# A change to a kernel

A Trainium2 kernel in raw Bass. Each change is traced through the code before it is run; then its result is given, and at the end why.

## The inputs

From the reference program:

~~~python
kernel_name = 'mk_decoder_postln_d2_seqx_r8_2ffb65'
~~~

The reference program's inputs, by name, type and shape:

~~~text
x: float32 [2, 256, 512]
ctx_4096: float32 [2, 512, 512]
mask_1x1xSxS2_ff0: float32 [1, 1, 256, 512]
L0_attn_wq: float32 [4096, 512]
L0_attn_wk: float32 [1024, 512]
L0_attn_wv: float32 [1024, 512]
L0_attn_wo: float32 [512, 4096]
L0_xattn_x1_scale: float32 [1]
L0_xattn_x1_zp: float32 [1]
L0_xattn_x2_scale: float32 [1]
L0_xattn_x2_zp: float32 [1]
L0_ffn_W_res: float32 [16, 512]
L0_ffn_W_pre: float32 [4, 512]
L0_ffn_W_post: float32 [4, 512]
L0_ffn_H_res_base: float32 [4, 4]
L0_ffn_H_pre_base: float32 [4]
L0_ffn_H_post_base: float32 [4]
L0_ffn_gate: float32 [1]
L0_ffn_W_branch: float32 [128, 128]
L1_attn_Wq: float32 [4096, 512]
L1_attn_Wk: float32 [1024, 512]
L1_attn_Wv: float32 [1024, 512]
L1_attn_Wo: float32 [512, 4096]
L1_attn_Wg: float32 [4096, 512]
L1_attn_Win: float32 [32, 512]
L1_attn_dt_bias: float32 [32]
L1_attn_A_log_bias: float32 [32]
L1_attn_gnorm_w: float32 [128]
L1_xattn_Wq: float32 [4096, 512]
L1_xattn_Wk: float32 [1024, 512]
L1_xattn_Wv: float32 [1024, 512]
L1_xattn_Wo: float32 [512, 4096]
L1_xattn_q_norm_w: float32 [128]
L1_xattn_k_norm_w: float32 [128]
L1_ffn_weight: float32 [512, 512]
L1_ffn_bias: float32 [512]
L1_ffn_lora_A: float32 [3, 16, 512]
L1_ffn_lora_B: float32 [3, 512, 16]
L1_ffn_lora_start_indices: int32 [4]
~~~

## The kernel

This version passes the check below. Parts that the changes do not touch are left out, as marked.

~~~python
from contextlib import ExitStack
import math
import concourse.bass as bass
from concourse import mybir
F32 = mybir.dt.float32
F32R = mybir.dt.float32r
BF16 = mybir.dt.bfloat16
I32 = mybir.dt.int32
ALU = mybir.AluOpType
ACT = mybir.ActivationFunctionType
AX = mybir.AxisListType
P = 128
B, L, D = 2, 256, 512
T = B * L
NT = T // P
KC = D // P
C = 512
CT = C // P
HD = 128
NG, GH = 8, 4
# ... lines 21 to 27 left out
STREAMS = 4
LORA, RANK = 3, 16
ROUND = 12582912.0
def decoder_kernel(nc, a, out):
    sems = {}
    with ExitStack() as ctx:
        address = {}
        def sb(name, shape, dt=F32):
            address[name] = -(-nc.sbuf_base // 32) * 32
            return ctx.enter_context(nc.sbuf_tensor(name, shape, dt))
        def over(name, shape, host, skip=0):
            return nc.alloc_sbuf_tensor_at(name, shape, F32R, offset=address[host] + skip)
        def sem(name):
            if name not in sems:
                sems[name] = ctx.enter_context(nc.semaphore(name))
            return sems[name]
        def due(value):
            return not isinstance(value, int) or value > 0
        x = sb("x", [P, NT, D])
        xT = sb("xT", [P, KC, T])
        wq = [sb(f"wq{i}", [P, KC, GH * HD]) for i in range(2)]
        wkv = [sb(f"wkv{i}", [P, KC, 2 * HD]) for i in range(2)]
        wo = [sb(f"wo{i}", [P, GH, D]) for i in range(2)]
        wg = [sb(f"wg{i}", [P, KC, GH * HD]) for i in range(2)]
        qT = [sb(f"qT{i}", [P, GH, T]) for i in range(2)]
        kT = [sb(f"kT{i}", [P, B * C]) for i in range(2)]
        v = [sb(f"v{i}", [P, B * CT, HD]) for i in range(2)]
        attT = [sb(f"attT{i}", [P, GH, T]) for i in range(2)]
# ... lines 56 to 60 left out
        identb = sb("identb", [P, P], BF16)
# ... lines 62 to 71 left out
        bank = [ctx.enter_context(nc.psum_tensor(f"bank{i}", [P, 512], F32)) for i in range(8)]
# ... lines 73 to 88 left out
        cols = sb("cols", [P, 10, NG * GH])
# ... lines 90 to 93 left out
        ones = sb("ones", [P, P])
        dvec = sb("dvec", [P, 4])
        yss = [sb(f"yss{i}", [P, 3, GH]) for i in range(2)]
        amask = sb("amask", [P, 2, C])
# ... lines 98 to 101 left out
        low = sb("low", [64, T])
# ... lines 103 to 107 left out
        def groups(engine, body, count=NG):
            for g in range(2):
                body(g, g)
            with engine.Fori(1, count // 2) as i:
                for p in range(2):
                    body(2 * i + p, p)
        def piped_groups(engine, body):
            for g in range(2):
                body(g, g, False)
            with engine.Fori(1, NG // 2 - 1) as i:
                for p in range(2):
                    body(2 * i + p, p, False)
            for g in range(NG - 2, NG):
                body(g, g % 2, g == NG - 1)
        def rope_psum_copies(eng, l, g, j, src):
# ... lines 123 to 127 left out
            eng.activation(tmp[2 + j % 2][64:128, :], src[0:64, :], ACT.Copy).then_inc(sem(f"{l}_unproj"), 1)
        def rope_sin_part(eng, l, g, j):
            eng.wait_ge(sem(f"{l}_unproj"), 5 * g + j + 1)
            if due(5 * g + j - 1):
                eng.wait_ge(sem(f"{l}_rope"), 5 * g + j - 1)
            eng.tensor_tensor(halves(tmp[4 + j % 2]), halves(tmp[2 + j % 2]), per_batch(sin),
                              ALU.mult).then_inc(sem(f"{l}_sinp"), 1)
# ... lines 135 to 144 left out
        def per_batch(t):
            return t[:, :].unsqueeze(1).broadcast_to([P, B, L])
        def product(eng, dst, lhs, rhs, start, stop):
            (a_high, a_low), (b_high, b_low) = lhs, rhs
# ... lines 149 to 154 stand in the diff
            if done:
                last.then_inc(sem(done), 1)
        def out_mm(eng, l, p, dst, t, heads, cnt=None):
            for h in heads:
                last = eng.matmul(dst[:, :], attT[p][:, h, t * P:(t + 1) * P], wo[p][:, h, :],
                                  start=(h == 0), stop=(h == GH - 1))
            if heads[-1] == GH - 1:
                last.then_inc(sem(f"{l}_out"), 1)
        def residual_add(eng, l, g, t, src):
            eng.wait_ge(sem(f"{l}_out"), 4 * g + t + 1)
# ... lines 165 to 167 left out
        OUT_BANKS = [3, 4, 1, 0]
        def load_group(sp, l, g, p, extra=(), before=()):
            for name, per in before:
                sp.wait_ge(sem(name), per * (NG - 1 + g))
            for name, dst, src, used, per in (("wkv", wkv, a[f"{l}_wkv"], "kvdone", 1),
                                              ("wq", wq, a[f"{l}_wq"], "proj", 5), *extra,
                                              ("wo", wo, a[f"{l}_wo"], "out", 4)):
                if due(per * (g - 1)):
# ... lines 176 to 190 stand in the diff
                    for c in range(KC):
                        last = pe.matmul(bank[2][:, t * P:(t + 1) * P], xT[:, c, t * P:(t + 1) * P],
# ... lines 193 to 205 stand in the diff
                    if due(8 * g + s - 1):
                        pe.wait_ge(sem("l0_scaled"), 8 * g + s - 1)
                    pe.wait_ge(sem("l0_rope"), 5 * g + 2 + h)
                    k0 = kT[p][:, b * L:b * L + P]
# ... lines 210 to 217 left out
                def turn_probs(s):
# ... lines 219 to 223 left out
                    for at in (0, P, 2 * P):
                        done = pe.transpose(dst[:, at:at + P], src[:, at:at + P], ident[:, :])
                    done.then_inc(sem("l0_turn"), 1)
                def values(s):
                    h, b = s // B, s % B
                    dst = bank[7 if s % 2 == 0 else 2]
# ... lines 230 to 236 stand in the diff
                    pe.matmul(dst[:, P:L], v[p][:, 2 * b + 1, :], pt[:, L:L + P], start=False, stop=True,
                              skip_group_check=True).then_inc(sem("l0_value"), 1)
                def pair(step, h):
                    step(B * h)
                    step(B * h + 1)
# ... lines 242 to 263 left out
                pair(values, 2)
# ... lines 265 to 282 stand in the diff
                query(0, 0, h)
            piped_groups(nc.tensor, body)
        def l0_scalar(act):
# ... lines 286 to 291 left out
            def body(g, p, last):
                def exps(s):
# ... lines 294 to 296 left out
                    for n, (at, to) in enumerate(((0, P), (P, 3 * P))):
                        done = act.activation(prob[s % 2][:, 0, at:to], logit[s % 2][:, 0, at:to], ACT.Exp,
                                              bias=rmax[s % 2][:, n:n + 1],
                                              accum_out=rsum[s % 2][:, n:n + 1])
                    done.then_inc(sem("l0_exp"), 1)
                def turned(s):
# ... lines 303 to 305 left out
                    act.activation(probT[s % 2][:, :, :].rearrange("p a b -> p (a b)")[:, 0:3 * P],
                                   bank[5 + s % 2][:, 0:3 * P], ACT.Copy).then_inc(sem("l0_turned"), 1)
# ... lines 308 to 314 stand in the diff
                    step(B * h + 1)
                n = None if last else g + 1
                pair(exps, 0)
                if not last:
                    rope_psum_copies(act, "l0", n, 0, bank[0])
                pair(turned, 0)
# ... lines 321 to 328 stand in the diff
                if not last:
                    rope_psum_copies(act, "l0", n, 1, bank[1])
                pair(headed, 1)
# ... lines 332 to 335 left out
                if not last:
                    rope_psum_copies(act, "l0", n, 3, bank[1])
                pair(headed, 2)
                if not last:
# ... lines 340 to 355 stand in the diff
                    dve.wait_ge(sem("l0_score"), 8 * g + s + 1)
# ... lines 357 to 361 left out
                    for n, (at, to) in enumerate(((0, P), (P, 3 * P))):
                        done = dve.tensor_reduce(rmax[s % 2][:, n:n + 1], logit[s % 2][:, 0, at:to], AX.X,
                                                 ALU.max, negate=True)
                    done.then_inc(sem("l0_max"), 1)
                def normalise(s):
# ... lines 367 to 369 left out
                    for n, (at, to) in enumerate(((0, P), (P, 3 * P))):
# ... lines 371 to 376 stand in the diff
                n = None if last else g + 1
                pair(maxima, 0)
                pair(normalise, 0)
                pair(maxima, 1)
                if not last:
                    if due(8 * (n - 1)):
# ... lines 383 to 398 stand in the diff
                if isinstance(g, int) and g == 1:
# ... lines 400 to 405 stand in the diff
            piped_groups(nc.vector, body)
        TURN_BANKS = [5, 6, 7, 2]
        def ln_vector(dve, n, after=None):
# ... lines 409 to 418 left out
            for t in range(NT):
                dve.tensor_scalar(x[:, t, :], x[:, t, :], mv[:, t, 0:1], lnr[:, 1, t:t + 1],
                                  ALU.subtract, ALU.mult).then_inc(sem("ln_x"), 1)
# ... lines 422 to 432 left out
        def ln_split(dve, n):
            for t in range(NT):
                dve.wait_ge(sem("ln_xT"), NT * n + t + 1)
                cols = slice(t * P, (t + 1) * P)
                dve.tensor_tensor(xT_low[:, :, cols],
                                  bank[TURN_BANKS[t]][:, :].rearrange("p (c t) -> p c t", c=KC),
                                  xT_high[:, :, cols].bitcast(F32), ALU.subtract).then_inc(sem("xT_low"), 1)
        def ln_scalar(act, n, high=None):
# ... lines 441 to 446 left out
        def fake_quant(eng, t, k, done, seen=0):
            s, z, r = quant[:, 2 * k:2 * k + 1], quant[:, 2 * k + 1:2 * k + 2], quant[:, 4 + k:5 + k]
            src, dst = t if isinstance(t, tuple) else (t, t)
            for n, (a0, a1, o0, o1) in enumerate(((r, z, ALU.mult, ALU.add), (0.0, 255.0, ALU.max, ALU.min),
                                                  (ROUND, ROUND, ALU.add, ALU.subtract),
                                                  (z, s, ALU.subtract, ALU.mult))):
                if n:
                    if due(seen + n):
                        eng.wait_ge(sem(done), seen + n)
                eng.tensor_scalar(dst, src if n == 0 else dst, a0, a1, o0, o1).then_inc(sem(done), 1)
        def cross_vector(dve):
            q1 = attT[0]
            for t in range(NT):
                dve.wait_ge(sem("ln_xT"), t + 1)
                cols = slice(t * P, (t + 1) * P)
# ... lines 462 to 466 left out
        def cross_tensor(pe):
            q1 = attT[0]
            pe.wait_ge(sem("quant_c"), B * CT)
# ... lines 470 to 508 left out
        def mix_vector(dve):
# ... lines 510 to 578 left out
            for t in range(NT):
# ... lines 580 to 582 left out
                at = [0] * STREAMS
                for j in range(STREAMS):
# ... lines 585 to 591 left out
                    for i in range(STREAMS):
                        acci = acc[:, i * P:(i + 1) * P]
                        h = hres[:, t, i * 4 + j:i * 4 + j + 1]
                        if due(at[i]):
                            dve.wait_ge(sem("mixed"), at[i])
# ... lines 597 to 604 left out
        def sink_rounds(eng, who, r0, n, h4=None, over_rows=None, over_cols=None):
            for k in range(n):
                for side in range(2):
                    half_step = 2 * (r0 + k) + side
                    factor = zsm[:, 4 + side, :]
                    if who == "pool":
# ... lines 611 to 616 left out
                        else:
                            eng.tensor_tensor(fac[:, side, :], factor, ones[:, 0:16], ALU.mult).then_inc(sem("gathered"), 1)
# ... lines 619 to 663 left out
        def decay(b, blk):
            flat = probT[b][:, :, :].rearrange("p a b -> p (a b)")
# ... lines 666 to 672 stand in the diff
            last.then_inc(sem("dt"), 1)
            pe.wait_ge(sem("dt_vector"), 4)
            for n in range(10):
                src, at = ((row(6), n * P), (row(5), (n - 4) * P), (row(7), (n - 8) * L))[(n >= 4) + (n >= 8)]
# ... lines 677 to 683 stand in the diff
            act.wait_ge(sem("dt_vector"), 2)
# ... lines 685 to 717 left out
        def l1_load_rows(sp, g, p):
            for b in range(B):
# ... lines 720 to 722 left out
                sp.dma_start(grow(b, p), src.unsqueeze(0).broadcast_to([P, GH, L])).then_inc(sem(f"l1_rows{b}{p}"), 16)
        def l1_tensor(pe):
            def body(g, p):
                turn = 8 * (g - p) + 16
# ... lines 727 to 747 left out
                def outputs(b):
                    pe.wait_ge(sem("l1_v"), g + 1)
                    for c in range(2):
                        n = 2 * b + c
                        pe.wait_ge(sem("l1_w"), 6 * g + 3 * b + (1 if c == 0 else 3))
                        if due(4 * g + n - 1):
                            pe.wait_ge(sem("l1_z"), 4 * g + n - 1)
                        for h in range(GH):
                            hs = slice(h * P, (h + 1) * P)
                            last = pe.matmul(bank[6 + c][:, hs], decay(b, c)[:, hs], v[p][:, 2 * b, :],
                                             start=True, stop=(c == 0))
                            if c:
                                last = pe.matmul(bank[6 + c][:, hs], decay(b, 2)[:, hs], v[p][:, 2 * b + 1, :],
                                                 start=False, stop=True)
                        last.then_inc(sem("l1_y"), 1)
# ... lines 763 to 814 left out
        def l1_scalar(act):
            def body(g, p):
# ... lines 817 to 824 left out
                def sigmoid(t):
# ... lines 826 to 829 left out
                    at = 3 * (4 * g + t)
# ... lines 831 to 873 left out
        def l1_gpsimd(pool):
            def body(g, p):
                for j in range(5):
                    rope_sin_part(pool, "l1", g, j)
                for t in range(NT):
                    pool.wait_ge(sem("l1_sig"), 3 * (4 * g + t + 1))
                    pool.tensor_tensor(q2[:, 4 * p + t, :], q2[:, 4 * p + t, :], sig[t % 2][:, :],
                                       ALU.mult).then_inc(sem("l1_sil"), 1)
                for n in range(NT):
                    pool.wait_ge(sem("l1_ymean"), 4 * g + n + 1)
                    if due(4 * g + n - 1):
                        pool.wait_ge(sem("l1_z"), 4 * g + n - 1)
                    pool.tensor_tensor(yss[n % 2][:, 2, :], yss[n % 2][:, 1, :], half[:, :], ALU.pow)\
                        .then_inc(sem("l1_yrms"), 1)
            groups(nc.gpsimd, body)
        def l1_vector(dve):
            def body(g, p):
# ... lines 891 to 932 left out
                dve.tensor_copy(gc[p][:, :, :], cols[:, :, bass.ds(GH * g, GH)]).then_inc(sem("l1_gc"), 1)
# ... lines 934 to 982 left out
        def kv_tensor(pe):
            def body(g, p):
                pe.wait_ge(sem(f"kv_w{p}"), 8 * (g - p) + 16)
                weights = kT[p][:, :].rearrange("p (c n) -> p c n", c=KC)
                for n in range(4):
                    if due(4 * g + n - 1):
                        pe.wait_ge(sem("kv_copied"), 4 * g + n - 1)
                    for i in range(2):
                        t = 2 * n + i
                        for c in range(KC):
                            last = pe.matmul(bank[KV_BANKS[n % 2]][:, i * 256:(i + 1) * 256],
                                             wg[t // CT][:, c, t % CT * P:(t % CT + 1) * P], weights[:, c, :],
                                             start=(c == 0), stop=(c == KC - 1))
                    last.then_inc(sem("kv_proj"), 1)
            for b in range(B):
                pe.wait_ge(sem(f"ld_ctxT{b}"), 16)
            groups(nc.tensor, body)
        def kv_copy(act, unit):
# ... lines 1001 to 1006 left out
            for dst, at in ((logit, 0), (prob, HD)):
                last = act.activation(flat(dst[p])[:, n * 256:(n + 1) * 256].rearrange("p (t c) -> p t c", t=2),
                                      src[:, :, at:at + HD], ACT.Copy)
# ... lines 1010 to 1021 stand in the diff
            def source(name):
                return a[name][bass.ds(g, 1)]
            if first:
                sp.wait_ge(sem("l1_rope"), 5 * NG)
                sp.wait_ge(sem("l1_out"), 4 * (NG - 1 + g))
# ... lines 1027 to 1032 left out
            if due(4 * (g - 1)):
                sp.wait_ge(sem("x_proj"), 4 * (g - 1))
# ... lines 1035 to 1039 left out
            if due(4 * (g - 1)):
                sp.wait_ge(sem("x_out"), 4 * (g - 1))
# ... lines 1042 to 1054 stand in the diff
                    if due(4 * (n - 2) + 3 + h):
                        pe.wait_ge(sem("x_added"), 4 * (n - 2) + 3 + h)
# ... lines 1057 to 1067 stand in the diff
                    last = pe.matmul(bank[(h + 1) % 2][:, t:t + 1], tmp[2 + h % 2][:, t * P:(t + 1) * P],
                                     ones[:, 0:1], start=True, stop=True)
# ... lines 1070 to 1078 left out
            def body(g, p, last_group):
                n, turn = g + 1, 8 * (g - p) + 16
# ... lines 1081 to 1096 left out
                def turn_probs(s):
                    pe.wait_ge(sem("x_norm"), 8 * g + s + 1)
                    for half_ in range(2):
                        if due(16 * g + 2 * (s - 1) + half_ + 1):
                            pe.wait_ge(sem("x_turned"), 16 * g + 2 * (s - 1) + half_ + 1)
                        for kt in range(2):
                            for c in range(2):
                                last = pe.transpose(bank[5 + half_][:, kt * L + c * P:kt * L + (c + 1) * P],
                                                    prob[s % 2][:, c, (2 * half_ + kt) * P:(2 * half_ + kt + 1) * P],
                                                    ident[:, :])
# ... lines 1107 to 1114 stand in the diff
                        last = pe.matmul(bank[VALUE_BANKS[s % 2]][:, 0:L], v[p][:, b * CT + kt, :],
                                         probT[s % 2][:, kt, :], start=(kt == 0), stop=(kt == CT - 1))
# ... lines 1117 to 1125 left out
                pe.wait_ge(sem(f"x_values{p}"), turn)
# ... lines 1127 to 1134 left out
                ahead(query, 3)
                turn_probs(7)
# ... lines 1137 to 1165 stand in the diff
            turn_keys(0, 0)
            piped_groups(nc.tensor, body)
        VALUE_BANKS = [2, 7]
        def x_scalar(act):
# ... lines 1170 to 1177 left out
            def query(n, p, h):
                act.wait_ge(sem("x_proj"), 4 * n + h + 1)
# ... lines 1180 to 1185 left out
                act.activation(qT[p][:, h, :], bank[(h + 1) % 2][:, :], ACT.Copy).then_inc(sem("x_q"), 1)
            def keys_out(n, p):
                for half_ in range(2):
                    act.wait_ge(sem("x_kturn"), 2 * n + half_ + 1)
                    act.activation(kT[p][:, half_ * C:(half_ + 1) * C], bank[5 + half_][:, :], ACT.Copy,
                                   scale=dvec[:, 3:4]).then_inc(sem("x_k"), 1)
            def body(g, p, last_group):
# ... lines 1193 to 1204 left out
                def turned(s):
                    if due(8 * g + s - 1):
                        act.wait_ge(sem("x_value"), 8 * g + s - 1)
                    for half_ in range(2):
                        act.wait_ge(sem("x_turn"), 16 * g + 2 * s + half_ + 1)
                        act.activation(probT[s % 2][:, 2 * half_:2 * half_ + 2, :].rearrange("p a b -> p (a b)"),
                                       bank[5 + half_][:, :], ACT.Copy).then_inc(sem("x_turned"), 1)
                def headed(s):
                    h, b = s // B, s % B
                    if s == 0:
                        if due(4 * g):
                            act.wait_ge(sem("x_out"), 4 * g)
                    act.wait_ge(sem("x_value"), 8 * g + s + 1)
                    act.activation(att_high[:, h, b * L:(b + 1) * L], bank[VALUE_BANKS[s % 2]][:, 0:L],
                                   ACT.Copy).then_inc(sem("x_headed"), 1)
# ... lines 1220 to 1238 left out
            squares(0, 0)
            for h in range(GH):
# ... lines 1241 to 1255 stand in the diff
            split(pool, wq_high[0], wq_low[0], wq[0], x_wq_ready(0))
        def x_gpsimd(pool):
# ... lines 1258 to 1266 left out
            def body(g, p, last_group):
                if not last_group:
                    key_pow(g + 1)
                pool.wait_ge(sem(f"x_wo{p}"), 8 * (g - p) + 16)
                if due(4 * g):
                    pool.wait_ge(sem("x_out"), 4 * g)
                split(pool, wo_high, wo_low[p], wo[p], x_wo_ready(g, last_group))
                if not last_group:
                    query_pow(g + 1, 1 - p, 0)
                    query_pow(g + 1, 1 - p, 1)
                if not isinstance(g, int) or g < NG - 2:
                    if due(8 * (g - p) + 32):
                        pool.wait_ge(sem(f"x_wq{p}"), 8 * (g - p) + 32)
                    split(pool, wq_high[p], wq_low[p], wq[p], x_wq_ready(g + 2))
                if not last_group:
                    query_pow(g + 1, 1 - p, 2)
                    query_pow(g + 1, 1 - p, 3)
# ... lines 1284 to 1287 left out
            pool.wait_ge(sem("l1_gate"), 4 * NG)
# ... lines 1289 to 1292 left out
        def x_vector(dve):
# ... lines 1294 to 1307 left out
            def body(g, p, last_group):
# ... lines 1309 to 1333 left out
                def low(s):
                    h, b = s // B, s % B
# ... lines 1336 to 1342 stand in the diff
                ahead(key_mean)
# ... lines 1344 to 1356 left out
                low(5)
                ahead(query_mean, 3)
                low(6)
# ... lines 1360 to 1366 stand in the diff
            for h in range(GH):
# ... lines 1368 to 1371 left out
        def ffn_tensor(pe):
# ... lines 1373 to 1377 left out
            for t in range(NT):
# ... lines 1379 to 1381 left out
                pe.wait_ge(sem("low"), 2)
# ... lines 1383 to 1392 left out
        def ffn_vector(dve):
            dve.wait_ge(sem("lora"), 1)
            dve.wait_ge(sem("low_ones"), 1)
            for b in range(B):
                dve.tensor_scalar(low[0:NR, b * L:(b + 1) * L], bank[7][0:NR, b * L:(b + 1) * L],
                                  sel[:, b:b + 1], None, ALU.mult).then_inc(sem("low"), 1)
# ... lines 1399 to 1404 left out
        def _(sp):
# ... lines 1406 to 1412 stand in the diff
            for dst, name in ((quant[:, 0:4], "quant"), (base[:, :], "base"), (gate[:, 0:1], "gate")):
                sp.dma_start(dst, a[name].broadcast_to([P, dst.shape[1]])).then_inc(sem("ld_small"), 16)
# ... lines 1415 to 1429 stand in the diff
                load_group(sp, "l1", g, g, (), (("l0_kvdone", 1), ("l0_proj", 5), ("l0_out", 4)))
            kv_sync(sp)
            gate_load = (("wg", wg, a["l1_wg"], "gate", 4),)
            for g in range(2):
                sp.wait_ge(sem("kv_proj"), 4 * NG)
                sp.dma_start(wg[g][:, :, :], a["l1_wg"][g]).then_inc(sem(f"l1_wg{g}"), 16)
            for g in range(2):
                sp.wait_ge(sem(f"kv_out{g}"), 32 * NG // 2)
# ... lines 1438 to 1448 left out
            sp.dma_start(amask[:, :, :], a["amask"]).then_inc(sem("ld_mask"), 16)
# ... lines 1450 to 1452 left out
            sp.wait_ge(sem("x_proj"), 4 * (NG - 1))
            sp.dma_start(wq[0][:, :, :], a["ffn_w"]).then_inc(sem("ld_ffn"), 16)
            for dst, name in ((loraA[:, :, :], "loraA"), (loraB[:, :], "loraB"), (lim[:, :], "lim")):
                sp.dma_start(dst, a[name]).then_inc(sem("ld_ffn"), 16)
            sp.dma_start(starts[:, :], a["starts"].broadcast_to([LORA * RANK, 4])).then_inc(sem("ld_ffn"), 16)
# ... lines 1458 to 1462 left out
        def _(act):
# ... lines 1464 to 1471 left out
            ln_scalar(act, 3, xT_high)
            x_scalar(act)
            ln_scalar(act, 4)
# ... lines 1475 to 1486 stand in the diff
            x_gpsimd_first(pool)
            ln_gpsimd(pool, 3)
            pool.memset(low[:, :], 1.0).then_inc(sem("low_ones"), 1)
            x_gpsimd(pool)
            ln_gpsimd(pool, 4)
            ln_gpsimd(pool, 5)
# ... lines 1493 to 1499 stand in the diff
            ln_tensor(pe, 1)
            mix_tensor(pe)
            kv_tensor(pe)
            pe.wait_ge(sem("kv_copied"), 4 * NG)
            ln_tensor(pe, 2)
# ... lines 1505 to 1517 stand in the diff
            dve.tensor_scalar(gate[:, 1:2], gate[:, 0:1], -1.0, 80.0, ALU.mult, ALU.min).then_inc(sem("quant"), 1)
            l0_vector(dve)
            ln_vector(dve, 0, ("l0_added", 4 * (NG - 1) + 1))
            cross_vector(dve)
# ... lines 1522 to 1528 stand in the diff
            ln_split(dve, 3)
# ... lines 1530 to 1610 left out
~~~

## The check

Each version is built for the chip and then run in the instruction-level simulator with its race detector on. The run must end, and the outputs must be finite and agree with the reference within bounds. A version can fail by a data race, a semaphore race, a deadlock, NaN or inf, wrong values, a read of memory that it has not written, or a refusal by the build. The simulator fills memory that was never written with NaN and refuses most reads of bytes that still belong to an earlier tile.

## Change 1, to the kernel above

~~~diff
--- before.py
+++ after.py
@@ -149,6 +149,27 @@
             eng.matmul(dst, a_high, b_high, start=start, stop=False)
             eng.matmul(dst, a_low, b_high, start=False, stop=False)
             return eng.matmul(dst, a_high, b_low, start=False, stop=stop)
+        def split(pool, high, low, t, ready):
+            one = ones[:, 0:1].broadcast_to([P, t.shape[2]])
+            for c in range(t.shape[1]):
+                last = pool.tensor_tensor(high[:, c, :], t[:, c, :], one, ALU.mult)
+            last.then_inc(sem("split"), 1)
+            pool.wait_ge(sem("split"), ready - 1)
+            for c in range(t.shape[1]):
+                last = pool.tensor_tensor(low[:, c, :], t[:, c, :], high[:, c, :].bitcast(F32), ALU.subtract)
+            last.then_inc(sem("split"), 1)
+        def project_split(eng, dst, w, cols, rhs, done):
+            for c in range(KC):
+                last = product(eng, dst, (w[0][:, c, cols], w[1][:, c, cols]), (rhs[0][c][:, :], rhs[1][c][:, :]),
+                               c == 0, c == KC - 1)
+            last.then_inc(sem(done), 1)
+        def out_split(eng, l, dst, t, heads, w):
+            cols = slice(t * P, (t + 1) * P)
+            for h in heads:
+                last = product(eng, dst[:, :], (att_high[:, h, cols], att_low[:, h, cols]),
+                               (w[0][:, h, :], w[1][:, h, :]), h == 0, h == GH - 1)
+            if heads[-1] == GH - 1:
+                last.then_inc(sem(f"{l}_out"), 1)
         def project(eng, dst, w, cols, rhs, done=None):
             for c in range(KC):
                 last = eng.matmul(dst, w[:, c, cols], rhs[:, c, :], start=(c == 0), stop=(c == KC - 1))
@@ -176,15 +197,32 @@
                     sp.wait_ge(sem(f"{l}_{used}"), per * (g - 1))
                 sp.dma_start(dst[p][:, :, :], src[bass.ds(g, 1)].rearrange("a p c n -> (a p) c n"))\
                   .then_inc(sem(f"{l}_{name}{p}"), 16)
+        att_high = over("att_high", [P, GH, T], "attT0")
+        att_low = over("att_low", [P, GH, T], "attT1")
+        wq_high = [over(f"wq_high{i}", [P, KC, GH * HD], f"wg{i}") for i in range(2)]
+        wq_low = [over(f"wq_low{i}", [P, KC, GH * HD], f"wq{i}") for i in range(2)]
+        wo_low = [over(f"wo_low{i}", [P, GH, D], f"wo{i}") for i in range(2)]
+        l0_wo_high = over("l0_wo_high", [P, GH, D], "wg1")
+        l0_wk = [over(f"l0_wk{i}", [P, KC, HD], f"kT{i}", T * 4) for i in range(2)]
+        l0_xT = ([over(f"l0_xT_high{c}", [P, T], host, at) for c, (host, at) in
+                  enumerate((("sig0", 0), ("sig1", 0), ("amask", 0), ("amask", C * 4)))],
+                 [over(f"l0_xT_low{c}", [P, T], host, C * 4)
+                  for c, host in enumerate(("logit0", "logit1", "prob0", "prob1"))])
+        def l0_wk_ready(n):
+            return 2 if isinstance(n, int) and n == 0 else 6 * n - 2
+        def l0_wo_ready(g, last):
+            return 46 if last else 6 * g + 8
+        L0_SPLIT = 46
         def l0_tensor(pe):
             def loads(n, p):
                 return 8 * (n - p) + 16
             def key(n, p):
-                pe.wait_ge(sem(f"l0_wkv{p}"), loads(n, p))
+                pe.wait_ge(sem("split"), l0_wk_ready(n))
                 if due(5 * n):
                     pe.wait_ge(sem("l0_unproj"), 5 * n)
-                project(pe, bank[0][:, :], wkv[p], slice(0, HD), xT, "l0_proj")
+                project_split(pe, bank[0][:, :], l0_wk, slice(0, HD), l0_xT, "l0_proj")
             def value(n, p):
+                pe.wait_ge(sem(f"l0_wkv{p}"), loads(n, p))
                 if due(8 * (n - 1)):
                     pe.wait_ge(sem("l0_headed"), 8 * (n - 1))
                 for t in range(NT):
@@ -193,13 +231,15 @@
                                          wkv[p][:, c, HD:2 * HD], start=(c == 0), stop=(c == KC - 1))
                 last.then_inc(sem("l0_kvdone"), 1)
             def query(n, p, h):
-                if h == 0:
-                    pe.wait_ge(sem(f"l0_wq{p}"), loads(n, p))
+                if isinstance(n, int) and n == 0:
+                    pe.wait_ge(sem("xT_low"), 2 * KC)
+                else:
+                    pe.wait_ge(sem("split"), 6 * n)
                 if due(5 * n + h):
                     pe.wait_ge(sem("l0_unproj"), 5 * n + h)
-                project(pe, bank[(h + 1) % 2][:, :], wq[p], slice(h * HD, (h + 1) * HD), xT, "l0_proj")
+                project_split(pe, bank[(h + 1) % 2][:, :], (wq_high[0], wq_low[p]),
+                              slice(h * HD, (h + 1) * HD), l0_xT, "l0_proj")
             def body(g, p, last):
-                turn = 8 * (g - p) + 16
                 def scores(s):
                     h, b = s // B, s % B
                     dst = bank[3 + s % 2]
@@ -230,7 +270,7 @@
                     pe.wait_ge(sem("l0_turned"), 8 * g + s + 1)
                     pe.wait_ge(sem("l0_v"), g + 1 if last else g + 2)
                     if due(8 * g + s - 1):
-                        pe.wait_ge(sem("l0_headed"), 8 * g + s - 1)
+                        pe.wait_ge(sem("att_low"), 8 * g + s - 1)
                     pt = probT[s % 2][:, :, :].rearrange("p a b -> p (a b)")
                     pe.matmul(dst[:, 0:L], v[p][:, 2 * b, :], pt[:, 0:L], start=True, stop=False,
                               skip_group_check=True)
@@ -265,18 +305,19 @@
                 if not last:
                     query(n, 1 - p, 3)
                 pair(turn_probs, 3)
-                pe.wait_ge(sem(f"l0_wo{p}"), turn)
+                w = (l0_wo_high, wo_low[p])
+                pe.wait_ge(sem("split"), l0_wo_ready(g, last))
                 pe.wait_ge(sem("l0_scaled"), 8 * g + 8)
-                pe.wait_ge(sem("l0_headed"), 8 * g + 6)
-                out_mm(pe, "l0", p, bank[3], 0, [0, 1, 2])
+                pe.wait_ge(sem("att_low"), 8 * g + 6)
+                out_split(pe, "l0", bank[3], 0, [0, 1, 2], w)
                 pair(values, 3)
-                out_mm(pe, "l0", p, bank[4], 1, [0, 1, 2])
-                pe.wait_ge(sem("l0_headed"), 8 * g + 8)
-                out_mm(pe, "l0", p, bank[3], 0, [3])
-                out_mm(pe, "l0", p, bank[4], 1, [3])
+                out_split(pe, "l0", bank[4], 1, [0, 1, 2], w)
+                pe.wait_ge(sem("att_low"), 8 * g + 8)
+                out_split(pe, "l0", bank[3], 0, [3], w)
+                out_split(pe, "l0", bank[4], 1, [3], w)
                 pe.wait_ge(sem("l0_unproj"), 5 * (g + 2) if not last else 5 * NG)
-                out_mm(pe, "l0", p, bank[1], 2, [0, 1, 2, 3])
-                out_mm(pe, "l0", p, bank[0], 3, [0, 1, 2, 3])
+                out_split(pe, "l0", bank[1], 2, [0, 1, 2, 3], w)
+                out_split(pe, "l0", bank[0], 3, [0, 1, 2, 3], w)
             key(0, 0)
             value(0, 0)
             for h in range(GH):
@@ -308,7 +349,7 @@
                 def headed(s):
                     h, b = s // B, s % B
                     act.wait_ge(sem("l0_value"), 8 * g + s + 1)
-                    act.activation(attT[p][:, h, b * L:(b + 1) * L], bank[7 if s % 2 == 0 else 2][:, 0:L],
+                    act.activation(att_high[:, h, b * L:(b + 1) * L], bank[7 if s % 2 == 0 else 2][:, 0:L],
                                    ACT.Copy).then_inc(sem("l0_headed"), 1)
                 def pair(step, h):
                     step(B * h)
@@ -321,8 +362,8 @@
                 pair(exps, 1)
                 if not last:
                     value(n, 1 - p)
-                if due(4 * (g - 1)):
-                    act.wait_ge(sem("l0_out"), 4 * (g - 1))
+                if due(4 * g):
+                    act.wait_ge(sem("l0_out"), 4 * g)
                 pair(headed, 0)
                 pair(turned, 1)
                 pair(exps, 2)
@@ -340,16 +381,50 @@
                     rope_psum_copies(act, "l0", n, 4, bank[0])
                 pair(turned, 3)
                 pair(headed, 3)
+            act.wait_ge(sem("ld_xT"), 16)
+            for c in range(KC):
+                act.activation(l0_xT[0][c][:, :], xT[:, c, :], ACT.Copy).then_inc(sem("first_high"), 1)
+            act.wait_ge(sem("l0_wq0"), 16)
+            for c in range(KC):
+                act.activation(wq_high[0][:, c, :], wq[0][:, c, :], ACT.Copy).then_inc(sem("first_high"), 1)
             rope_psum_copies(act, "l0", 0, 0, bank[0])
             value(0, 0)
             for h in range(GH):
                 rope_psum_copies(act, "l0", 0, h + 1, bank[(h + 1) % 2])
             piped_groups(nc.scalar, body)
         def l0_gpsimd(pool):
-            def body(g, p):
-                for j in range(5):
-                    rope_sin_part(pool, "l0", g, j)
-            groups(nc.gpsimd, body)
+            def split_keys(n, p, ready):
+                if due(8 * (n - p) + 16):
+                    pool.wait_ge(sem(f"l0_wkv{p}"), 8 * (n - p) + 16)
+                if due(5 * (n - 1) + 1):
+                    pool.wait_ge(sem("l0_proj"), 5 * (n - 1) + 1)
+                split(pool, l0_wk[0], l0_wk[1], wkv[p][:, :, 0:HD], ready)
+            def body(g, p, last):
+                n = g + 1
+                if not last:
+                    if due(8 * (n - (1 - p)) + 16):
+                        pool.wait_ge(sem(f"l0_wq{1 - p}"), 8 * (n - (1 - p)) + 16)
+                    if due(5 * n):
+                        pool.wait_ge(sem("l0_proj"), 5 * n)
+                    split(pool, wq_high[0], wq_low[1 - p], wq[1 - p], 6 * n)
+                    rope_sin_part(pool, "l0", n, 0)
+                pool.wait_ge(sem(f"l0_wo{p}"), 8 * (g - p) + 16)
+                if due(4 * g):
+                    pool.wait_ge(sem("l0_out"), 4 * g)
+                split(pool, l0_wo_high, wo_low[p], wo[p], l0_wo_ready(g, last))
+                if not last:
+                    rope_sin_part(pool, "l0", n, 1)
+                if not isinstance(g, int) or g < NG - 2:
+                    split_keys(g + 2, p, l0_wk_ready(g + 2))
+                if not last:
+                    for j in range(2, 5):
+                        rope_sin_part(pool, "l0", n, j)
+            split_keys(0, 0, l0_wk_ready(0))
+            rope_sin_part(pool, "l0", 0, 0)
+            split_keys(1, 1, l0_wk_ready(1))
+            for j in range(1, 5):
+                rope_sin_part(pool, "l0", 0, j)
+            piped_groups(nc.gpsimd, body)
         def l0_vector(dve):
             def body(g, p, last):
                 def maxima(s):
@@ -371,6 +446,12 @@
                         done = dve.tensor_scalar(prob[s % 2][:, 0, at:to], prob[s % 2][:, 0, at:to],
                                                  rsum[s % 2][:, 2 + n:3 + n], None, ALU.mult)
                     done.then_inc(sem("l0_norm"), 1)
+                def rest(s):
+                    h, b = s // B, s % B
+                    dve.wait_ge(sem("l0_headed"), 8 * g + s + 1)
+                    at = (slice(None), h, slice(b * L, (b + 1) * L))
+                    dve.tensor_tensor(att_low[at], bank[7 if s % 2 == 0 else 2][:, 0:L],
+                                      att_high[at].bitcast(F32), ALU.subtract).then_inc(sem("att_low"), 1)
                 def pair(step, h):
                     step(B * h)
                     step(B * h + 1)
@@ -383,16 +464,21 @@
                         dve.wait_ge(sem("l0_score"), 8 * (n - 1))
                     rope_sum(dve, "l0", n, 0, kT[1 - p][:, 0:T])
                 pair(normalise, 1)
+                pair(rest, 0)
                 pair(maxima, 2)
+                pair(rest, 1)
                 pair(normalise, 2)
                 if not last:
                     rope_sum(dve, "l0", n, 1, qT[1 - p][:, 0, :])
                 pair(maxima, 3)
                 if not last:
                     rope_sum(dve, "l0", n, 2, qT[1 - p][:, 1, :])
+                pair(rest, 2)
                 pair(normalise, 3)
                 if not last:
                     rope_sum(dve, "l0", n, 3, qT[1 - p][:, 2, :])
+                pair(rest, 3)
+                if not last:
                     rope_sum(dve, "l0", n, 4, qT[1 - p][:, 3, :])
                 for t in range(NT):
                     residual_add(dve, "l0", g, t, bank[OUT_BANKS[t]])
@@ -400,6 +486,14 @@
                     dve.wait_ge(sem("ld_ctx"), 16)
                     for t in range(0, B * CT, 4):
                         fake_quant(dve, q2[:, t:t + 4, :], 1, "quant_c", t)
+            for c in range(KC):
+                dve.wait_ge(sem("first_high"), c + 1)
+                dve.tensor_tensor(l0_xT[1][c][:, :], xT[:, c, :], l0_xT[0][c][:, :].bitcast(F32), ALU.subtract)\
+                   .then_inc(sem("xT_low"), 1)
+            for c in range(KC):
+                dve.wait_ge(sem("first_high"), KC + c + 1)
+                dve.tensor_tensor(wq_low[0][:, c, :], wq[0][:, c, :], wq_high[0][:, c, :].bitcast(F32),
+                                  ALU.subtract).then_inc(sem("xT_low"), 1)
             rope_sum(dve, "l0", 0, 0, kT[0][:, 0:T])
             for h in range(GH):
                 rope_sum(dve, "l0", 0, h + 1, qT[0][:, h, :])
@@ -666,7 +760,7 @@
             return flat[:, blk * 512:(blk + 1) * 512] if blk < 2 else tmp[6 + b][:, :]
         L1_OUT = [1, 0, 3, 4]
         def dt_tensor(pe):
-            pe.wait_ge(sem("ld_l1"), 16 * 5)
+            pe.wait_ge(sem("ld_l1"), 16 * 4)
             pe.wait_ge(sem("ln_xT"), NT * 3)
             for c in range(KC):
                 last = pe.matmul(bank[0][0:NG * GH, :], win[:, c, :], xT[:, c, :], start=(c == 0), stop=(c == KC - 1))
@@ -677,7 +771,7 @@
                 last = pe.transpose(bank[1][:, n * 32:(n + 1) * 32], src[:, at:at + P], ident[0:32, 0:32])
             last.then_inc(sem("dt_turn"), 1)
         def dt_scalar(act):
-            act.wait_ge(sem("ld_l1"), 16 * 5)
+            act.wait_ge(sem("ld_l1"), 16 * 4)
             act.activation(hvec[:, 2:3], hvec[:, 1:2], ACT.Exp).then_inc(sem("dt_scalar"), 1)
             act.wait_ge(sem("dt_vector"), 1)
             act.activation(row(1), row(1), ACT.Exp).then_inc(sem("dt_scalar"), 1)
@@ -1010,12 +1104,10 @@
             last.then_inc(sem("kv_copied"), 1)
         xT_high = over("xT_high", [P, KC, T], "q2")
         xT_low = over("xT_low", [P, KC, T], "xT")
-        wq_high = [over(f"wq_high{i}", [P, KC, GH * HD], f"wg{i}") for i in range(2)]
-        wq_low = [over(f"wq_low{i}", [P, KC, GH * HD], f"wq{i}") for i in range(2)]
+        x_xT = [[t[:, c, :] for c in range(KC)] for t in (xT_high, xT_low)]
+        X_SPLIT = L0_SPLIT
+        X_LOW = 8 * NG
         wo_high = over("wo_high", [P, GH, D], "q2", KC * T * 4)
-        wo_low = [over(f"wo_low{i}", [P, GH, D], f"wo{i}") for i in range(2)]
-        att_high = over("att_high", [P, GH, T], "attT0")
-        att_low = over("att_low", [P, GH, T], "attT1")
         def raw_keys(p, half_):
             return tmp[4 * p + half_]
         def x_load(sp, g, p, first=False):
@@ -1042,13 +1134,13 @@
             sp.dma_start(wo[p][:, :, :], source("x_wo").rearrange("a p c n -> (a p) c n"))\
               .then_inc(sem(f"x_wo{p}"), 16)
         def x_wo_ready(g, last_group=False):
-            return 4 * g + (4 if last_group else 6)
+            return X_SPLIT + 4 * g + (4 if last_group else 6)
         def x_wq_ready(n):
-            return 2 if isinstance(n, int) and n == 0 else 4 * n
+            return X_SPLIT + (2 if isinstance(n, int) and n == 0 else 4 * n)
         def x_tensor(pe):
             def query(n, p, h):
                 if h == 0:
-                    pe.wait_ge(sem("x_split"), x_wq_ready(n))
+                    pe.wait_ge(sem("split"), x_wq_ready(n))
                 if h < 2:
                     if due(4 * (n - 1) + 3 + h):
                         pe.wait_ge(sem("x_qmean"), 4 * (n - 1) + 3 + h)
@@ -1057,11 +1149,8 @@
                 else:
                     if due(4 * n + h - 1):
                         pe.wait_ge(sem("x_qmean"), 4 * n + h - 1)
-                cols = slice(h * HD, (h + 1) * HD)
-                for c in range(KC):
-                    last = product(pe, bank[(h + 1) % 2][:, :], (wq_high[p][:, c, cols], wq_low[p][:, c, cols]),
-                                   (xT_high[:, c, :], xT_low[:, c, :]), c == 0, c == KC - 1)
-                last.then_inc(sem("x_proj"), 1)
+                project_split(pe, bank[(h + 1) % 2][:, :], (wq_high[p], wq_low[p]),
+                              slice(h * HD, (h + 1) * HD), x_xT, "x_proj")
             def query_sums(n, p, h):
                 pe.wait_ge(sem("x_q"), 4 * n + h + 1)
                 for t in range(NT):
@@ -1107,8 +1196,8 @@
                         last.then_inc(sem("x_turn"), 1)
                 def values(s):
                     b = s % B
-                    if due(8 * g + s - 1):
-                        pe.wait_ge(sem("x_low"), 8 * g + s - 1)
+                    if due(X_LOW + 8 * g + s - 1):
+                        pe.wait_ge(sem("att_low"), X_LOW + 8 * g + s - 1)
                     for kt in range(CT):
                         if kt % 2 == 0:
                             pe.wait_ge(sem("x_turned"), 16 * g + 2 * s + kt // 2 + 1)
@@ -1137,29 +1226,23 @@
                 values(6)
                 ahead(query_sums, 3)
                 ahead(turn_keys)
-                def outputs(dst, t, heads):
-                    for h in heads:
-                        cols = slice(t * P, (t + 1) * P)
-                        last = product(pe, dst[:, :], (att_high[:, h, cols], att_low[:, h, cols]),
-                                       (wo_high[:, h, :], wo_low[p][:, h, :]), h == 0, h == GH - 1)
-                    if heads[-1] == GH - 1:
-                        last.then_inc(sem("x_out"), 1)
-                pe.wait_ge(sem("x_split"), x_wo_ready(g, last_group))
+                w = (wo_high, wo_low[p])
+                pe.wait_ge(sem("split"), x_wo_ready(g, last_group))
                 pe.wait_ge(sem("x_scaled"), 16 * g + 16)
-                pe.wait_ge(sem("x_low"), 8 * g + 6)
-                outputs(bank[3], 0, [0, 1, 2])
+                pe.wait_ge(sem("att_low"), X_LOW + 8 * g + 6)
+                out_split(pe, "x", bank[3], 0, [0, 1, 2], w)
                 values(7)
-                outputs(bank[4], 1, [0, 1, 2])
-                pe.wait_ge(sem("x_low"), 8 * g + 8)
-                outputs(bank[3], 0, [3])
-                outputs(bank[4], 1, [3])
+                out_split(pe, "x", bank[4], 1, [0, 1, 2], w)
+                pe.wait_ge(sem("att_low"), X_LOW + 8 * g + 8)
+                out_split(pe, "x", bank[3], 0, [3], w)
+                out_split(pe, "x", bank[4], 1, [3], w)
                 if last_group:
                     if due(4 * g):
                         pe.wait_ge(sem("x_added"), 4 * g)
                 for t in (2, 3):
                     if not last_group:
                         pe.wait_ge(sem("x_qmean"), 4 * n + t + 1)
-                    outputs(bank[OUT_BANKS[t]], t, [0, 1, 2, 3])
+                    out_split(pe, "x", bank[OUT_BANKS[t]], t, [0, 1, 2, 3], w)
             for h in range(GH):
                 query(0, 0, h)
                 query_sums(0, 0, h)
@@ -1241,15 +1324,6 @@
                 query(0, 0, h)
             keys_out(0, 0)
             piped_groups(nc.scalar, body)
-        def split(pool, high, low, t, ready):
-            one = ones[:, 0:1].broadcast_to([P, t.shape[2]])
-            for c in range(t.shape[1]):
-                last = pool.tensor_tensor(high[:, c, :], t[:, c, :], one, ALU.mult)
-            last.then_inc(sem("x_split"), 1)
-            pool.wait_ge(sem("x_split"), ready - 1)
-            for c in range(t.shape[1]):
-                last = pool.tensor_tensor(low[:, c, :], t[:, c, :], high[:, c, :].bitcast(F32), ALU.subtract)
-            last.then_inc(sem("x_split"), 1)
         def x_gpsimd_first(pool):
             pool.wait_ge(sem("l1_gate"), 4 * (NG - 1))
             pool.wait_ge(sem("x_wq0"), 16)
@@ -1336,7 +1410,7 @@
                     dve.wait_ge(sem("x_headed"), 8 * g + s + 1)
                     at = (slice(None), h, slice(b * L, (b + 1) * L))
                     dve.tensor_tensor(att_low[at], bank[VALUE_BANKS[s % 2]][:, 0:L], att_high[at].bitcast(F32),
-                                      ALU.subtract).then_inc(sem("x_low"), 1)
+                                      ALU.subtract).then_inc(sem("att_low"), 1)
                 logits(0)
                 logits(1)
                 normalise(0)
@@ -1360,7 +1434,7 @@
                 low(7)
                 for t in range(NT):
                     residual_add(dve, "x", g, t, bank[OUT_BANKS[t]])
-            dve.wait_ge(sem("ld_l1"), 16 * 5)
+            dve.wait_ge(sem("ld_l1"), 16 * 4)
             dve.tensor_tensor(dvec[:, 3:4], dvec[:, 1:2], dvec[:, 2:3], ALU.mult)
             key_mean(0, 0)
             norm_keys(0, 0)
@@ -1406,7 +1480,7 @@
             sp.dma_start(xT[:, :, :], a["xT"]).then_inc(sem("ld_xT"), 16)
             load_group(sp, "l0", 0, 0)
             for dst, name in ((ident, "ident"), (cos, "cos"), (sin, "sin"), (keys, "keys"), (causal, "causal"),
-                              (identb, "identb")):
+                              (identb, "identb"), (ones, "ones")):
                 sp.dma_start(dst[:, :], a[name]).then_inc(sem("ld_const"), 16)
             sp.dma_start(x[:, :, :], a["x"]).then_inc(sem("ld_x"), 16)
             load_group(sp, "l0", 1, 1)
@@ -1415,15 +1489,16 @@
             for dst, name in ((wmix[:, :, :], "wmix"), (branch[:, :], "branch"), (eye4[:, :], "eye4")):
                 sp.dma_start(dst, a[name]).then_inc(sem("ld_small"), 16)
             sp.dma_start(q2[:, :, :], a["ctx"]).then_inc(sem("ld_ctx"), 16)
-            for b in range(B):
-                sp.dma_start(wg[b][:, :, :], a["ctxT"][b]).then_inc(sem(f"ld_ctxT{b}"), 16)
             with nc.sync.Fori(1, NG // 2) as i:
                 for p in range(2):
                     load_group(sp, "l0", 2 * i + p, p)
             for dst, name in ((win[:, :, :], "win"), (hvec[:, 0:2], "hvec"), (lower[:, :], "lower"),
-                              (ones[:, :], "ones"), (dvec[:, 0:3], "dvec")):
+                              (dvec[:, 0:3], "dvec")):
                 sp.dma_start(dst, a[name]).then_inc(sem("ld_l1"), 16)
             sp.wait_ge(sem("l0_score"), 8 * NG)
+            sp.wait_ge(sem("l0_out"), 4 * NG)
+            for b in range(B):
+                sp.dma_start(wg[b][:, :, :], a["ctxT"][b]).then_inc(sem(f"ld_ctxT{b}"), 16)
             for g in range(2):
                 kv_weights_load(sp, g, g)
             for g in range(2):
@@ -1475,12 +1550,11 @@
         @block.gpsimd
         def _(pool):
             pool.memset(half[:, :], -0.5).then_inc(sem("half"), 1)
-            pool.wait_ge(sem("ld_const"), 6 * 16)
+            pool.wait_ge(sem("ld_const"), 7 * 16)
             l0_gpsimd(pool)
             ln_gpsimd(pool, 0)
             ln_gpsimd(pool, 1)
             mix_gpsimd(pool)
-            pool.wait_ge(sem("ld_l1"), 16 * 5)
             sink_gpsimd(pool)
             ln_gpsimd(pool, 2)
             l1_gpsimd(pool)
@@ -1493,7 +1567,7 @@
         @block.tensor
         def _(pe):
             pe.wait_ge(sem("ld_xT"), 16)
-            pe.wait_ge(sem("ld_const"), 6 * 16)
+            pe.wait_ge(sem("ld_const"), 7 * 16)
             l0_tensor(pe)
             ln_tensor(pe, 0)
             cross_tensor(pe)
@@ -1505,13 +1579,13 @@
             dt_tensor(pe)
             l1_tensor(pe)
             ln_tensor(pe, 3)
-            pe.wait_ge(sem("xT_low"), NT)
+            pe.wait_ge(sem("xT_low"), 2 * KC + NT)
             x_tensor(pe)
             ln_tensor(pe, 4)
             ffn_tensor(pe)
         @block.vector
         def _(dve):
-            dve.wait_ge(sem("ld_const"), 6 * 16)
+            dve.wait_ge(sem("ld_const"), 7 * 16)
             dve.wait_ge(sem("ld_x"), 16)
             dve.wait_ge(sem("ld_small"), 6 * 16)
             dve.reciprocal(quant[:, 4:6], quant[:, 0:4:2])
@@ -1522,7 +1596,7 @@
             ln_vector(dve, 1, ("cross_added", 1))
             mix_vector(dve)
             ln_vector(dve, 2, ("mixed", NT * 24 - (NT - 1)))
-            dve.wait_ge(sem("ld_l1"), 16 * 5)
+            dve.wait_ge(sem("ld_l1"), 16 * 4)
             dt_vector(dve)
             l1_vector(dve)
             ln_vector(dve, 3, ("l1_added", 4 * (NG - 1) + 1))
~~~

### Trace

1. Hunks in order.
 - Shared `split`, on semaphore `split`, and `project_split` and `out_split` are added.
 - Overlays are added: `att_high`/`att_low` on attT0/1, `wq_high` on wg0/1, `wq_low` on wq, `wo_low` on wo, `l0_wo_high` on wg1, `l0_wk` on the upper halves of kT0/1. `l0_xT` high parts lie on sig0, sig1, amask, amask+2048; low parts on logit0/1 and prob0/1 at +2048.
 - PE: `key`, `value` and `query` get new waits; `values` waits `att_low`; outputs become `out_split`.
 - ACT: `headed` writes `att_high`, the `l0_out` wait tightens to 4g, and a `first_high` prologue of 8 copies is added.
 - Pool: keys, wq and wo are split between the sine parts.
 - DVE: `rest` and an `xT_low` prologue of 8 subtracts are added.
 - `ld_l1` goes from 5 to 4 and `ld_const` from 6 to 7.
 - x section: `x_split` becomes `split` offset by 46, and `x_low` becomes `att_low` offset by 64.
 - SP: `ones` is loaded early, and `ctxT` loads move after `l0_out` >= 32. Pool loses its `ld_l1` wait.

2. Overlay sizes. `kT` is [P, 1024] fp32, 4096 bytes. `l0_wk` is 4*128*4 = 2048 bytes at offset 2048, so it ends at the row's end. L0 keys use `kT[..][:, 0:T]`, the lower 2048 bytes. `amask` is 4096 bytes and holds two [P,512] parts. The L0 printed accesses to `logit` and `prob` use index 0 of the middle dimension, so the parts at C*4 stay clear of them.

3. Does the `split` count match every ready value? Pool gives keys 0: 1,2; keys 1: 3,4 (6*1-2 = 4). Body 0: wq 1 at 6, wo 0 at 8, keys 2 at 10 = 6*2-2. Body 1: 12, 14, 16. Middle body 4: wq 5 at 30, wo at 32, keys 6 at 34. Body 6: wq 7 at 42, wo at 44, no keys. Body 7: wo at 46, which is the `last` value. Total 16+14+16 = 46 = `L0_SPLIT`. The first x split then waits 47 and ends at 48 = `x_wq_ready(0)`. The counts agree.

4. Is a single `l0_wk` safe against the next split? `split_keys(n)` waits `l0_proj` >= 5(n-1)+1, which is the completion of key(n-1). For n=1 that is 1, for n=5 it is 21. `wq_high[0]` is refilled after `l0_proj` >= 5n, all projections of group n-1. `l0_wo_high` is refilled after `l0_out` >= 4g. These lines close the reuse.

5. Can an SP load overwrite `wkv[p]` while Pool still splits it? The load for g waits `kvdone` >= g-1, so value(g-2) has finished. The prologue shows key(0) before value(0), with key waiting on its split. The later order inside the body is in lines left out.

6. Who orders the first key projection after its operands? `key(0, 0)` runs `pe.wait_ge(sem("split"), l0_wk_ready(n))`, that is `split` >= 2. `due(0)` is false, so no `l0_unproj` wait is issued. It then calls `project_split(pe, bank[0][:, :], l0_wk, slice(0, HD), l0_xT, "l0_proj")`, and `product` holds only matmuls. These read `l0_xT[0][c]` and `l0_xT[1][c]` for c = 0..3.
 - The writers are ACT, `act.activation(l0_xT[0][c][:, :], xT[:, c, :], ACT.Copy)` with `first_high`, and DVE, `dve.tensor_tensor(l0_xT[1][c][:, :], ...)` with `xT_low`.

7. Does `split` >= 2 carry those writes? Pool reaches it after the `half` memset, `ld_const` >= 112 and `l0_wkv0` >= 16. `split_keys(0, 0, ...)` waits on no ACT or DVE semaphore: the `l0_proj` value 5*(-1)+1 = -4 is not due. So 2 on `split` says only that `l0_wk` is ready.

8. Does PE wait elsewhere before? The tensor block shows `ld_xT` >= 16, `ld_const` >= 112, then `l0_tensor(pe)`. Its tail goes straight to `key(0, 0)`. The `ld_xT` wait covers the raw `xT`, which was the operand before the change; it does not cover the overlays. `pe.wait_ge(sem("xT_low"), 2 * KC)` stands only in `query` with n = 0, after both key(0) and value(0). The question of step 6 therefore stays open, and nothing printed closes it. The engines run independent streams ordered only by semaphores, as the Trainium skill's architecture overview states.

9. How does the timing fall? DVE passes `ld_const`, then also needs `ld_x` >= 16 and `ld_small` >= 96. SP issues `x`, all of load group 1 and the small tensors after the constants. Only then does DVE take its first subtract. Pool needs the constants and wkv0, plus eight short [P,128] operations. PE very likely reads the low overlays before DVE writes them. Those bytes would then be the NaN fill, but the missing order is a conflict whatever the timing: PE reads against the ACT and DVE writes to sig0/1, amask, logit0/1 and prob0/1.

10. Attention output. `headed` waits `l0_out` >= 4g, so group g-1's outputs have consumed `att_high`. `rest` waits `l0_headed` 8g+s+1 and reads bank 7 or 2. `values(s)` waits `att_low` 8g+s-1, meaning the read of s-2 is over before the bank is rewritten. Outputs wait 8g+6, then 8g+8. After L0 the count is 64 = `X_LOW`. These hold.

11. Does Pool block PE in a cycle? Body g first splits wq, which needs `l0_proj` 5(g+1), already due from the previous body. The wo split needs `l0_out` 4g, from the previous body. `split_keys(g+2)` needs key(g+1), which PE runs in body g on a split done one body earlier. The printed lines show no cycle; some of PE's and ACT's order is left out.

12. Remaining counts. `ld_l1` now has win, hvec, lower and dvec: 4. `ld_const` has 7 loads. The x tensor wait is 8+4 = 12, matching the eight L0 increments of `xT_low` plus four in `ln_split`. `ctxT` goes into wg0/wg1 after `l0_out` >= 32, so all readers of `l0_wo_high` have ended, and of `wq_high[0]` too since queries precede. Whether `sink_gpsimd` needed the removed `ld_l1` wait lies in left-out lines.

13. Forecast: the unordered read by `key(0, 0)` of `l0_xT` is certain on every schedule and comes at the very first matmuls. With the race detector on, it is expected to be named a data race. The nearest alternatives are the NaN or the unwritten read that the same hole produces.

Verdict before the run: it fails with a data race (chance of passing: 4 in 100).

### Result

The version read memory that it had not written, or went out of bounds.

~~~text
RuntimeError: Attempt to read data for sbuf tensor l0_xT_low0_64 (id: 106) accessed memory that's uninitialized
~~~

## Trying a fix

Steps 6 to 8 found this. `l0_xT_low0_64` is `l0_xT[1][0]`, which DVE's first `xT_low` subtract writes; `key(0, 0)` reads it behind `split` >= 2 alone. The repair must order the first key after four subtracts, each behind its `first_high` copy; the existing wait for eight comes only in `query`.

~~~diff
--- before.py
+++ after.py
@@ -218,4 +218,6 @@
                 return 8 * (n - p) + 16
             def key(n, p):
+                if isinstance(n, int) and n == 0:
+                    pe.wait_ge(sem("xT_low"), KC)
                 pe.wait_ge(sem("split"), l0_wk_ready(n))
                 if due(5 * n):
~~~

`xT_low` >= 4 counts DVE's four `l0_xT[1]` subtracts, and each of them waited for its ACT copy into `l0_xT[0]`, so both operands are ordered before `key(0, 0)`. The new wait closes no cycle: the DVE and ACT prologues need loads only, and the loads before them wait for nothing from PE. Later keys stay covered by PE order. A second fault may hide in left-out lines, such as those of `sink_gpsimd` after its lost `ld_l1` wait. Chance of passing: 83 in 100.

The patched version passed the check.

The pass confirms that waiting for the four subtracts cures the fault, with the split projections kept; no second fault showed, and the patched version was not run on a chip. All four are awaited before the first matmul, though the matmuls of the first chunk need only the first subtract. "`split` >= 2 alone" is too strong: PE also waited for `ld_xT` and `ld_const`. "loads only" is too: DVE's prologue also waits for ACT's `first_high`. Some of ACT's lines before its prologue are left out, so that the new wait closes no cycle rests there on the pass.

## Why change 1 failed

The deciding rule is the check's own: a version can fail by a read of memory that it has not written, here a matmul's. Before the change `key` projected from the loaded `xT`, which PE's `ld_xT` wait covered.

A chip could give wrong values: its engines run independent streams ordered only by semaphores, as the Trainium skill's architecture overview states, so the matmul could take stale bytes. No run on a chip is shown.

The trace in hindsight. Steps 6 to 8 found the cause, and the patched version's pass bears them out. Step 13 ranked the outcomes wrongly: it expected a data race and kept the unwritten read as one of the nearest alternatives. Step 9 already held most of the deciding fact: DVE is held back by loads that SP issues later, and the bytes would still be the fill. It did not add that the low overlays have no earlier writer in the printed code, which puts the unwritten read first. Step 9 also expected the NaN fill to be read; the simulator refused the read instead. Step 1 lists `split` and the `att_high`, `att_low`, `wq_high`, `wq_low` and `wo_low` overlays as added; the diff moves them up from the x section, and only `split` changes, in its semaphore. Step 13's "certain on every schedule" fits the missing order; the unwritten read depends on DVE being later than PE.

To carry over. When a projection switches from a loaded tensor to copies made by other engines, check that the first reader is ordered after each writer, by a wait on its semaphore or on one raised behind it. If those bytes have had no earlier writer and the writer is held back by later loads, forecast an uninitialized read ahead of a race.
